# A change to a kernel

A Trainium2 kernel in Tile for eight cores. Each change is traced through the code before it is run; then its result is given, and at the end why.

## The inputs

From the reference program:

~~~python
kernel_name = 'mk_adj_resnorm_d2_adj_r2_251bb5'
~~~

The reference program's inputs, by name, type and shape, before any split over the cores:

~~~text
x: bfloat16 [64, 128, 256]
adj: bfloat16 [64, 128, 128]
L0_gnn_W: bfloat16 [256, 512]
L1_gnn_W1: bfloat16 [512, 256]
L1_gnn_b1: bfloat16 [512]
L1_gnn_gamma: bfloat16 [512]
L1_gnn_beta: bfloat16 [512]
L1_gnn_W2: bfloat16 [256, 512]
L1_gnn_b2: bfloat16 [256]
~~~

## The kernel

This version passes the check below.

~~~python
import concourse.bass as bass
import concourse.tile as tile
from concourse import mybir
from concourse.libnrt import (
    PhysicalAddress,
    get_dma_mask_from_physical,
    logical_to_physical_core_id,
)
BF = mybir.dt.bfloat16
F32 = mybir.dt.float32
ALU = mybir.AluOpType
ACTF = mybir.ActivationFunctionType
AX = mybir.AxisListType
NG = 8
R = 4
GP = 2
P = 128
def input_shard_spec():
    ax = ("core_a", "core_b", "hbm")
    return {"x": (ax, None, None), "adj": (ax, None, None)}
def route(arm):
    rank = arm.logical % 8
    zero = logical_to_physical_core_id(arm.logical - rank, arm.node_id_4, trn_type="TRN2")
    pa = PhysicalAddress.from_phys(zero)
    mask = 0
    if rank:
        mask = get_dma_mask_from_physical(arm.pa.phys, zero)
    return rank, pa, mask
def kernel(tc, ins, outs):
    nc = tc.nc
    x, adj = ins["x"], ins["adj"]
    W, W1, W2 = ins["L0_gnn_W"], ins["L1_gnn_W1"], ins["L1_gnn_W2"]
    b1, gam, bet, b2 = ins["L1_gnn_b1"], ins["L1_gnn_gamma"], ins["L1_gnn_beta"], ins["L1_gnn_b2"]
    out = outs[0]
    V, S, T, G = nc.vector, nc.scalar, nc.tensor, nc.gpsimd
    PO, AC = "pool", "act"
    with (
        tc.sbuf_pool(name="const", bufs=1) as cp,
        tc.sbuf_pool(name="work", bufs=2) as wp,
        tc.psum_pool(name="p3", bufs=3) as p3,
        tc.psum_pool(name="p1", bufs=1) as p1,
    ):
        a_sb = cp.tile([P, NG, P], BF, name="a_sb")
        x_sb = cp.tile([P, NG, 256], BF, name="x_sb")
        w_sb = cp.tile([P, 2, 512], BF, name="w_sb")
        w1_sb = cp.tile([P, 4, 256], BF, name="w1_sb")
        w2_sb = cp.tile([P, 2, 512], BF, name="w2_sb")
        rows = cp.tile([1, 3, 512], BF, name="rows")
        pr = cp.tile([P, NG, P], BF, name="pr")
        qb2 = cp.tile([P, 256], BF, name="qb2")
        ones = cp.tile([P, 256], BF, name="ones")
        V.memset(ones[:], 1.0)
        G.memset(qb2[:], 0.0)
        ar = adj[:, :, :].rearrange("g i j -> i g j")
        xr = x[:, :, :].rearrange("g n f -> n g f")
        nc.sync.dma_start(out=a_sb[:, 0:4], in_=ar[:, 0:4])
        nc.scalar.dma_start(out=x_sb[:, 0:2], in_=xr[:, 0:2])
        nc.sync.dma_start(out=w_sb[:], in_=W[:, :].rearrange("(k p) f -> p k f", p=P))
        nc.scalar.dma_start(out=w1_sb[:], in_=W1[:, :].rearrange("(k p) f -> p k f", p=P))
        nc.sync.dma_start(out=a_sb[:, 4:8], in_=ar[:, 4:8])
        nc.scalar.dma_start(out=w2_sb[:], in_=W2[:, :].rearrange("(k p) f -> p k f", p=P))
        nc.sync.dma_start(out=rows[0:1, 0], in_=b1[:].unsqueeze(0))
        nc.sync.dma_start(out=rows[0:1, 1], in_=gam[:].unsqueeze(0))
        nc.sync.dma_start(out=rows[0:1, 2], in_=bet[:].unsqueeze(0))
        nc.sync.dma_start(out=x_sb[:, 2:4], in_=xr[:, 2:4])
        nc.sync.dma_start(out=x_sb[:, 4:8], in_=xr[:, 4:8])
        nc.sync.dma_start(out=qb2[1:2, :], in_=b2[:].unsqueeze(0))
        act0 = cp.tile([P, 1], F32, name="act0")
        S.activation(act0[:], ones[:, 0:1], ACTF.Sqrt)
        eps = cp.tile([P, 1], F32, name="eps")
        V.memset(eps[:], 1e-5)
        ident = cp.tile([P, P], BF, name="ident")
        G.memset(ident[:], 0.0)
        G.affine_select(out=ident[:], in_=ident[:], compare_op=ALU.not_equal, fill=1.0,
                        base=0, pattern=[[-1, P]], channel_multiplier=1)
        rhs = cp.tile([P, NG, 2, P], BF, name="rhs")
        G.tensor_copy(rhs[:, :, 0], ident[:].unsqueeze(1).broadcast_to([P, NG, P]))
        hhb = [cp.tile([P, 4, GP, 130], BF, name=f"hh{i}") for i in range(3)]
        for t_ in hhb:
            V.memset(t_[:, :, :, 128:129], 1.0 / 512)
        V.memset(pr[:], 0.0)
        G.memset(pr[0:2], 1.0)
        def ps(tag, shape, dt=F32):
            return (p3 if tag == "a" else p1).tile(shape, dt, tag=tag, name="ps_" + tag)
        def warm(n):
            w_ = ps("st", [P, 256])
            for _ in range(n):
                T.matmul(w_[:], ones[:, 0:P], ones[:], start=True, stop=True)
        def bc(ap, k):
            return ap.unsqueeze(2).broadcast_to([P, 4, k])
        h = cp.tile([P, NG, P], BF, name="h")
        hT = cp.tile([P, NG, P], BF, name="hTm")
        hTB = cp.tile([P, NG, P], BF, name="hTB")
        hTD = cp.tile([P, NG, P], BF, name="hTD")
        pT = cp.tile([P, NG, P], BF, name="pT")
        D_ = [dict(), dict()]
        def n_deg(q):
            gs = slice(q * 4, q * 4 + 4)
            D_[q]["deg"] = deg = cp.tile([P, 4], F32, name=f"deg{q}")
            V.tensor_reduce(deg[:], a_sb[:, gs], axis=AX.X, op=ALU.add)
            V.tensor_scalar(h[:, gs], a_sb[:, gs], 0.0, None, ALU.not_equal)
            V.tensor_scalar_max(deg[:], deg[:], 1e-6)
            V.reciprocal(deg[:], deg[:])
        def n_an(q, eng):
            deg = D_[q]["deg"]
            D_[q]["an"] = an = cp.tile([P, 4, P], BF, name=f"an{q}")
            if eng == PO:
                G.tensor_tensor(an[:], a_sb[:, q * 4:q * 4 + 4], bc(deg[:], P), ALU.mult)
            else:
                for g in range(4):
                    V.tensor_scalar_mul(an[:, g], a_sb[:, q * 4 + g], deg[:, g:g + 1])
        def n_tr(q, tag):
            an = D_[q]["an"]
            tp = ps(tag, [P, 4, P], BF)
            for g in range(4):
                T.transpose(tp[:, g], an[:, g], ident[:])
            S.copy(rhs[:, q * 4:q * 4 + 4, 1], tp[:])
        def c_w(q, tag):
            D_[q]["sp"] = sp = ps(tag, [P, 32])
            for g in range(4):
                T.matmul(sp[:, g:g + 1], a_sb[0:1, q * 4 + g, :], ones[0:1, 0:1], start=True, stop=True)
            D_[q]["wc"] = wcol = cp.tile([P, 4], BF, name=f"wcol{q}")
            V.tensor_copy(wcol[:], sp[:, 0:4])
            V.tensor_scalar(hT[:, q * 4:q * 4 + 4], rhs[:, q * 4:q * 4 + 4, 1], 0.0, None, ALU.not_equal)
        def c_d(q):
            sp, wcol = D_[q]["sp"], D_[q]["wc"]
            for g in range(4):
                T.matmul(sp[:, 16 + g:17 + g], h[:, q * 4 + g], ones[:, 0:1], start=True, stop=True)
                T.matmul(sp[:, 20 + g:21 + g], hT[:, q * 4 + g], wcol[:, g:g + 1], start=True, stop=True)
            d = sp[:, 16:24]
            dm = cp.tile([P, 8], F32, name=f"dm{q}")
            V.tensor_scalar_max(dm[:], d, 1e-30)
            V.reciprocal(dm[:], dm[:])
            D_[q]["dr"] = dr = cp.tile([P, 8], F32, name=f"dr{q}")
            V.scalar_tensor_tensor(dr[:], d, 0.0, dm[:], ALU.is_gt, ALU.mult)
            gs = slice(q * 4, q * 4 + 4)
            G.tensor_tensor(hTB[:, gs], hT[:, gs], bc(dr[:, 0:4], P), ALU.mult)
        def c_h(q, eng, tag):
            dr = D_[q]["dr"]
            gs = slice(q * 4, q * 4 + 4)
            hD = cp.tile([P, 4, P], BF, name=f"hD{q}")
            if eng == PO:
                G.tensor_tensor(hD[:], h[:, gs], bc(dr[:, 4:8], P), ALU.mult)
            else:
                for g in range(4):
                    V.tensor_scalar_mul(hD[:, g], h[:, q * 4 + g], dr[:, 4 + g:5 + g])
            D_[q]["tp2"] = tp2 = ps(tag, [P, 4, P], BF)
            for g in range(4):
                T.transpose(tp2[:, g], hD[:, g], ident[:])
            S.copy(hTD[:, gs], tp2[:])
        def c_p(q, tag):
            pps = ps(tag, [P, 4, P])
            for g in range(4):
                T.matmul(pps[:, g], hTB[:, q * 4 + g], hTD[:, q * 4 + g], start=True, stop=True)
            S.copy(pT[:, q * 4:q * 4 + 4], pps[:])
        def c_r(q, tag):
            rps = ps(tag, [1, 512])
            T.matmul(rps[:], ones[:, 0:1], pT[:, q * 4:q * 4 + 4], start=True, stop=True)
            S.copy(pr[0:1, q * 4:q * 4 + 4], rps[:])
        wT = cp.tile([P, 4, 256], BF, name="wT")
        w1T = cp.tile([P, 2, 512], BF, name="w1T")
        w2T = cp.tile([P, 4, 256], BF, name="w2T")
        w2cT = cp.tile([P, 4, 256], BF, name="w2cT")
        cols = cp.tile([P, 12], F32, name="cols")
        colb = cp.tile([P, 8], BF, name="colb")
        m1 = cp.tile([P, 4], F32, name="m1")
        m1b = cp.tile([P, 4], BF, name="m1b")
        def prep_w(half, tag):
            tp = ps(tag, [P, 2, 2, P], BF)
            for k in range(2):
                for o in range(2):
                    kk = 2 * half + k
                    T.transpose(tp[:, k, o], w_sb[:, o, kk * P:(kk + 1) * P], ident[:])
            S.copy(wT[:, 2 * half:2 * half + 2], tp[:])
        def prep_m1():
            V.tensor_reduce(m1[:], w1_sb[:], axis=AX.X, op=ALU.add)
            V.tensor_scalar(m1b[:], m1[:], -1.0 / 256, None, ALU.mult)
        def prep_w1(k, tag, eng):
            tp = ps(tag, [P, 4, P])
            for j in range(4):
                T.matmul(tp[:, j], w1_sb[:, j, k * P:(k + 1) * P], ident[:], start=True, stop=False)
                T.matmul(tp[:, j], m1b[:, j:j + 1].broadcast_to([P, P]), ident[:], start=False, stop=True)
            if eng == AC:
                S.copy(w1T[:, k], tp[:])
            else:
                V.tensor_copy(w1T[:, k], tp[:])
        def prep_cols(tag):
            sp = ps(tag, [P, 32])
            for k in range(3):
                for j in range(4):
                    T.matmul(sp[:, 4 * k + j:4 * k + j + 1], rows[0:1, k, j * P:(j + 1) * P], ones[0:1, 0:1],
                             start=True, stop=True)
            V.tensor_copy(cols[:], sp[:, 0:12])
            V.tensor_scalar(colb[:, 0:4], cols[:, 4:8], 1.0 / 512, None, ALU.mult)
            V.tensor_copy(colb[:, 4:8], cols[:, 8:12])
        def prep_w2a(tag):
            tp = ps(tag, [P, 4, 2, P], BF)
            for j in range(4):
                for o in range(2):
                    T.transpose(tp[:, j, o], w2_sb[:, o, j * P:(j + 1) * P], ident[:])
            S.copy(w2T[:], tp[:])
        def prep_w2b(tag, tag2):
            mps = ps(tag, [P, 256])
            for j in range(4):
                T.matmul(mps[:], colb[:, j:j + 1].broadcast_to([P, P]), w2T[:, j], start=(j == 0), stop=(j == 3))
            qps = ps(tag2, [1, 256])
            for j in range(4):
                T.matmul(qps[:], colb[:, 4 + j:5 + j], w2T[:, j], start=(j == 0), stop=(j == 3))
            S.copy(qb2[0:1, :], qps[:])
            for j in range(4):
                V.scalar_tensor_tensor(w2cT[:, j], w2T[:, j], cols[:, 4 + j:5 + j], mps[:], ALU.mult, ALU.subtract)
        mine = cp.tile([P, R, GP * 256], BF, name="mine")
        recv = cp.tile([P, 7, R, GP * 256], BF, name="recv")
        st_ = [dict() for _ in range(R)]
        def A(r):
            d = st_[r]
            d["catT"] = catT = wp.tile([P, GP, 2, 2, P], BF, name="catT")
            for i in range(GP):
                g = r * GP + i
                c_ = ps("a", [P, 2, 256])
                for k in range(2):
                    T.matmul(c_[:, k], x_sb[:, g, k * P:(k + 1) * P], rhs[:, g], start=True, stop=True)
                S.copy(catT[:, i], c_[:])
        def B(r):
            d = st_[r]
            catT = d["catT"]
            o_ = ps("b", [P, GP, 256])
            for i in range(GP):
                for c in range(4):
                    T.matmul(o_[:, i], catT[:, i, c % 2, c // 2], wT[:, c], start=(c == 0), stop=(c == 3))
            d["rr"] = rr = wp.tile([P, GP, 256], BF, name="rr")
            V.scalar_tensor_tensor(rr[:], o_[:], 0.0, x_sb[:, r * GP:(r + 1) * GP], ALU.max, ALU.add)
            d["s6"] = wp.tile([P, GP, 6], F32, name="s6")
        def B_bn(r, i):
            V.bn_stats(st_[r]["s6"][:, i], st_[r]["rr"][:, i])
        def B_sq(r):
            d = st_[r]
            mv = wp.tile([P, GP, 2], F32, name="mv")
            for i in range(GP):
                V.bn_aggr(mv[:, i], d["s6"][:, i])
            d["rs"] = rs = wp.tile([P, GP], F32, name="rs")
            S.activation(rs[:], mv[:, :, 1], ACTF.Sqrt, bias=eps[:])
        def B_p(r):
            d = st_[r]
            rs = d["rs"]
            V.reciprocal(rs[:], rs[:])
            d["pT1"] = pT1 = wp.tile([P, GP, P], BF, name="pT1")
            for i in range(GP):
                V.tensor_scalar_mul(pT1[:, i], pT[:, r * GP + i], rs[:, i:i + 1])
            d["dg"] = dg = wp.tile([P, GP, P], BF, name="dg")
            for i in range(GP):
                G.tensor_scalar(dg[:, i], ident[:], rs[:, i:i + 1], 2.0, ALU.mult, ALU.mult)
        def C(r):
            d = st_[r]
            u_ = ps("c", [P, 2, GP, P])
            for i in range(GP):
                for k in range(2):
                    T.matmul(u_[:, k, i], d["rr"][:, i, k * P:(k + 1) * P], d["pT1"][:, i], start=True, stop=True)
            d["uT"] = uT = wp.tile([P, 2, GP * P], BF, name="uT")
            S.copy(uT[:], u_[:])
        def Dm(r):
            d = st_[r]
            d["h_"] = []
            for j2 in range(2):
                h_ = ps("a", [P, 2, GP * P])
                for jj in range(2):
                    j = j2 * 2 + jj
                    for k in range(2):
                        T.matmul(h_[:, jj], w1T[:, k, j * P:(j + 1) * P], d["uT"][:, k], start=(k == 0), stop=(k == 1))
                d["h_"].append(h_)
        def De(r, j, eng):
            d = st_[r]
            hh = hhb[r % 3]
            src = d["h_"][j // 2][:, j % 2].rearrange("p (i n) -> p i n", i=GP)
            if eng == AC:
                S.activation(hh[:, j, :, 0:P], src, ACTF.Relu, bias=cols[:, j:j + 1])
            else:
                V.tensor_scalar(hh[:, j, :, 0:P], src, cols[:, j:j + 1], 0.0, ALU.add, ALU.max)
        def E(r):
            d = st_[r]
            hh = hhb[r % 3]
            d["g_"] = g_ = ps("c", [P, GP, 130])
            for i in range(GP):
                for j in range(4):
                    T.matmul(g_[:, i, 0:129], hh[:, j, i, 0:P], hh[:, j, i, 0:129], start=(j == 0), stop=(j == 3))
            d["v_"] = v_ = ps("v", [P, GP, 256])
            for i in range(GP):
                for j in range(4):
                    T.matmul(v_[:, i], hh[:, j, i, 0:P], w2cT[:, j], start=(j == 0), stop=(j == 3))
        def E_s(r):
            d = st_[r]
            g_ = d["g_"]
            s2 = wp.tile([P, GP], F32, name="s2")
            junk = wp.tile([P, GP, P], BF, name="junk")
            for i in range(GP):
                V.scalar_tensor_tensor(junk[:, i], g_[:, i, 0:P], 1.0 / 512, ident[:], ALU.mult, ALU.mult,
                                       accum_out=s2[:, i:i + 1])
            nv = wp.tile([P, GP], F32, name="nv")
            for i in range(GP):
                V.scalar_tensor_tensor(nv[:, i:i + 1], g_[:, i, 128:129], g_[:, i, 128:129], s2[:, i:i + 1],
                                       ALU.mult, ALU.subtract)
            V.tensor_scalar(nv[:], nv[:], -1.0, 0.0, ALU.mult, ALU.max)
            d["rs2"] = rs2 = wp.tile([P, GP], F32, name="rs2")
            S.activation(rs2[:], nv[:], ACTF.Sqrt, bias=eps[:])
        def E_v(r):
            d = st_[r]
            d["v"] = v = wp.tile([P, GP, 256], BF, name="v")
            S.copy(v[:], d["v_"][:])
        def E_p(r):
            d = st_[r]
            rs2 = d["rs2"]
            V.reciprocal(rs2[:], rs2[:])
            d["pT2"] = pT2 = wp.tile([P, GP, P], BF, name="pT2")
            for i in range(GP):
                V.tensor_scalar_mul(pT2[:, i], pT[:, r * GP + i], rs2[:, i:i + 1])
        def F(r):
            d = st_[r]
            d["y_"] = y_ = ps("y", [P, GP, 256])
            for i in range(GP):
                T.matmul(y_[:, i], d["dg"][:, i], d["rr"][:, i], start=True, stop=False)
                T.matmul(y_[:, i], pr[:, r * GP + i], qb2[:], start=False, stop=False)
                T.matmul(y_[:, i], d["pT2"][:, i], d["v"][:, i], start=False, stop=True)
        def F_s(r):
            d = st_[r]
            y_ = d["y_"]
            s6 = wp.tile([P, GP, 6], F32, name="s6f")
            d["mv"] = mv = wp.tile([P, GP, 2], F32, name="mvf")
            for i in range(GP):
                V.bn_stats(s6[:, i], y_[:, i])
            for i in range(GP):
                V.bn_aggr(mv[:, i], s6[:, i])
            d["rf"] = rf = wp.tile([P, GP], F32, name="rf")
            S.activation(rf[:], mv[:, :, 1], ACTF.Sqrt, bias=eps[:])
        def F_n(r):
            d = st_[r]
            rf = d["rf"]
            V.reciprocal(rf[:], rf[:])
            d["nm"] = nm = wp.tile([P, GP], F32, name="nm")
            V.scalar_tensor_tensor(nm[:], d["mv"][:, :, 0], -1.0, rf[:], ALU.mult, ALU.mult)
        def F_o(r):
            d = st_[r]
            for i in range(GP):
                S.activation(mine[:, r, i * 256:(i + 1) * 256], d["y_"][:, i], ACTF.Identity,
                             bias=d["nm"][:, i:i + 1], scale=d["rf"][:, i:i + 1])
        orr = out[:, :, :].rearrange("(s r i) n f -> n s r i f", s=8, r=R)
        ET = mybir.EngineType
        with tc.collective(replica_groups=[list(range(8))], shared_outs=[recv[:]], sems=R) as cc:
            with tc.manual_schedule(engines={ET.PE, ET.Activation, ET.DVE, ET.Pool}):
                warm(16)
                n_deg(0)
                n_an(0, AC)
                prep_w(0, "b")
                n_tr(0, "c")
                prep_w(1, "v")
                n_deg(1)
                A(0)
                c_w(0, "st")
                n_an(1, PO)
                c_d(0)
                B(0)
                c_h(0, AC, "y")
                prep_m1()
                prep_w2a("v")
                c_p(0, "c")
                B_bn(0, 0)
                B_bn(0, 1)
                B_sq(0)
                A(1)
                prep_w1(0, "y", AC)
                prep_w1(1, "st", AC)
                B_p(0)
                prep_cols("st")
                C(0)
                prep_w2b("v", "y")
                n_tr(1, "st")
                for r in range(R):
                    if r > 0:
                        C(r)
                        F(r - 1)
                        F_s(r - 1)
                    if r < R - 1:
                        B(r + 1)
                    if r > 0:
                        F_n(r - 1)
                    Dm(r)
                    De(r, 0, AC)
                    De(r, 1, AC)
                    if r > 0:
                        F_o(r - 1)
                    if r < R - 1:
                        B_bn(r + 1, 0)
                    De(r, 2, "dve")
                    De(r, 3, "dve")
                    if r == 0:
                        c_w(1, "st")
                    if r < R - 1:
                        B_bn(r + 1, 1)
                    if r < R - 2:
                        A(r + 2)
                    E(r)
                    if r < R - 1:
                        B_sq(r + 1)
                    if r == 0:
                        c_d(1)
                    E_s(r)
                    if r < R - 1:
                        B_p(r + 1)
                    E_v(r)
                    E_p(r)
                    if r == 0:
                        c_r(0, "st")
                        c_h(1, PO, "st")
                        c_p(1, "st")
                    if r == 1:
                        c_r(1, "st")
                F(R - 1)
                F_s(R - 1)
                F_n(R - 1)
                F_o(R - 1)
            for arm in tc.SwitchCoreId([mybir.EngineType.Pool, mybir.EngineType.SP], n=256):
                rank, pa, mask = route(arm)
                if rank:
                    for r in range(R):
                        cc.remote_dma(recv[:, rank - 1, r], mine[:, r], remote_sem=cc.sems[r],
                                      pid=pa.pnc, routing_id=pa.rid, dma_engine_mask=mask)
                else:
                    cc.wait_entry_barrier(synchronizes=[])
                    n = 0
                    for k in range(1, 8):
                        src = logical_to_physical_core_id(arm.logical + k, arm.node_id_4, trn_type="TRN2")
                        n += bin(get_dma_mask_from_physical(src, arm.pa.phys)).count("1")
                    for r in range(R):
                        nc.sync.dma_start(out=orr[:, 0, r], in_=mine[:, r].rearrange("p (i f) -> p i f", i=GP))
                        cc.wait_inc(cc.sems[r], n, acquire=[recv[:, :, r]])
                        for i in range(GP):
                            nc.sync.dma_start(out=orr[:, 1:8, r, i], in_=recv[:, :, r, i * 256:(i + 1) * 256])
~~~

## The check

Each version is built for the chip and then run in the instruction-level simulator with its race detector on. The run must end, and the outputs must be finite and agree with the reference within bounds. A version can fail by a data race, a semaphore race, a deadlock, NaN or inf, wrong values, a read of memory that it has not written, or a refusal by the build. The simulator fills memory that was never written with NaN and refuses most reads of bytes that still belong to an earlier tile. Tile gives a tile its slot at its first write; tiles of one tag take their slots in the order in which the code first writes them, while other ready work may be reordered; a deadlock over slots is found when the kernel is built.

## Change 1, to the kernel above

~~~diff
--- before.py
+++ after.py
@@ -12,7 +12,8 @@
 ACTF = mybir.ActivationFunctionType
 AX = mybir.AxisListType
 NG = 8
-R = 4
+ROUNDS = [(0,), (1, 2), (3, 4), (5, 6), (7,)]
+R = len(ROUNDS)
 GP = 2
 P = 128
 def input_shard_spec():
@@ -209,140 +210,169 @@
             S.copy(qb2[0:1, :], qps[:])
             for j in range(4):
                 V.scalar_tensor_tensor(w2cT[:, j], w2T[:, j], cols[:, 4 + j:5 + j], mps[:], ALU.mult, ALU.subtract)
-        mine = cp.tile([P, R, GP * 256], BF, name="mine")
-        recv = cp.tile([P, 7, R, GP * 256], BF, name="recv")
+        mine = cp.tile([P, NG, 256], BF, name="mine")
+        recv = cp.tile([P, 7, NG, 256], BF, name="recv")
         st_ = [dict() for _ in range(R)]
         def A(r):
             d = st_[r]
             d["catT"] = catT = wp.tile([P, GP, 2, 2, P], BF, name="catT")
-            for i in range(GP):
-                g = r * GP + i
+            for i, g in enumerate(ROUNDS[r]):
                 c_ = ps("a", [P, 2, 256])
                 for k in range(2):
                     T.matmul(c_[:, k], x_sb[:, g, k * P:(k + 1) * P], rhs[:, g], start=True, stop=True)
                 S.copy(catT[:, i], c_[:])
         def B(r):
             d = st_[r]
+            gs = ROUNDS[r]
             catT = d["catT"]
             o_ = ps("b", [P, GP, 256])
-            for i in range(GP):
+            for i in range(len(gs)):
                 for c in range(4):
                     T.matmul(o_[:, i], catT[:, i, c % 2, c // 2], wT[:, c], start=(c == 0), stop=(c == 3))
             d["rr"] = rr = wp.tile([P, GP, 256], BF, name="rr")
-            V.scalar_tensor_tensor(rr[:], o_[:], 0.0, x_sb[:, r * GP:(r + 1) * GP], ALU.max, ALU.add)
+            n = len(gs)
+            V.scalar_tensor_tensor(rr[:, 0:n], o_[:, 0:n], 0.0, x_sb[:, gs[0]:gs[0] + n], ALU.max, ALU.add)
             d["s6"] = wp.tile([P, GP, 6], F32, name="s6")
         def B_bn(r, i):
-            V.bn_stats(st_[r]["s6"][:, i], st_[r]["rr"][:, i])
+            if i < len(ROUNDS[r]):
+                V.bn_stats(st_[r]["s6"][:, i], st_[r]["rr"][:, i])
         def B_sq(r):
             d = st_[r]
+            n = len(ROUNDS[r])
             mv = wp.tile([P, GP, 2], F32, name="mv")
-            for i in range(GP):
+            for i in range(n):
                 V.bn_aggr(mv[:, i], d["s6"][:, i])
             d["rs"] = rs = wp.tile([P, GP], F32, name="rs")
-            S.activation(rs[:], mv[:, :, 1], ACTF.Sqrt, bias=eps[:])
-        def B_p(r):
-            d = st_[r]
+            S.activation(rs[:, 0:n], mv[:, 0:n, 1], ACTF.Sqrt, bias=eps[:])
+        def B_p(r, eng=PO):
+            d = st_[r]
+            gs = ROUNDS[r]
+            n = len(gs)
             rs = d["rs"]
-            V.reciprocal(rs[:], rs[:])
+            V.reciprocal(rs[:, 0:n], rs[:, 0:n])
             d["pT1"] = pT1 = wp.tile([P, GP, P], BF, name="pT1")
-            for i in range(GP):
-                V.tensor_scalar_mul(pT1[:, i], pT[:, r * GP + i], rs[:, i:i + 1])
+            for i, g in enumerate(gs):
+                V.tensor_scalar_mul(pT1[:, i], pT[:, g], rs[:, i:i + 1])
             d["dg"] = dg = wp.tile([P, GP, P], BF, name="dg")
-            for i in range(GP):
+            for i in range(n):
                 G.tensor_scalar(dg[:, i], ident[:], rs[:, i:i + 1], 2.0, ALU.mult, ALU.mult)
         def C(r):
             d = st_[r]
+            n = len(ROUNDS[r])
             u_ = ps("c", [P, 2, GP, P])
-            for i in range(GP):
+            for i in range(n):
                 for k in range(2):
                     T.matmul(u_[:, k, i], d["rr"][:, i, k * P:(k + 1) * P], d["pT1"][:, i], start=True, stop=True)
-            d["uT"] = uT = wp.tile([P, 2, GP * P], BF, name="uT")
-            S.copy(uT[:], u_[:])
+            d["uT"] = uT = wp.tile([P, 2, GP, P], BF, name="uT")
+            S.copy(uT[:, :, 0:n], u_[:, :, 0:n])
         def Dm(r):
             d = st_[r]
+            n = len(ROUNDS[r])
             d["h_"] = []
             for j2 in range(2):
-                h_ = ps("a", [P, 2, GP * P])
+                h_ = ps("a", [P, 2, GP, P])
                 for jj in range(2):
                     j = j2 * 2 + jj
                     for k in range(2):
-                        T.matmul(h_[:, jj], w1T[:, k, j * P:(j + 1) * P], d["uT"][:, k], start=(k == 0), stop=(k == 1))
+                        T.matmul(h_[:, jj, 0:n], w1T[:, k, j * P:(j + 1) * P], d["uT"][:, k, 0:n],
+                                 start=(k == 0), stop=(k == 1))
                 d["h_"].append(h_)
         def De(r, j, eng):
             d = st_[r]
-            hh = hhb[r % 3]
-            src = d["h_"][j // 2][:, j % 2].rearrange("p (i n) -> p i n", i=GP)
+            n = len(ROUNDS[r])
+            o, i = hhb[r % 3][:, j, 0:n, 0:P], d["h_"][j // 2][:, j % 2, 0:n]
             if eng == AC:
-                S.activation(hh[:, j, :, 0:P], src, ACTF.Relu, bias=cols[:, j:j + 1])
+                S.activation(o, i, ACTF.Relu, bias=cols[:, j:j + 1])
             else:
-                V.tensor_scalar(hh[:, j, :, 0:P], src, cols[:, j:j + 1], 0.0, ALU.add, ALU.max)
+                V.tensor_scalar(o, i, cols[:, j:j + 1], 0.0, ALU.add, ALU.max)
         def E(r):
             d = st_[r]
+            n = len(ROUNDS[r])
             hh = hhb[r % 3]
             d["g_"] = g_ = ps("c", [P, GP, 130])
-            for i in range(GP):
+            d["v_"] = v_ = ps("v", [P, GP, 256])
+            def mv(i, j):
+                T.matmul(v_[:, i], hh[:, j, i, 0:P], w2cT[:, j], start=(j == 0), stop=(j == 3))
+            for j in range(4):
+                for i in range(n):
+                    T.matmul(g_[:, i, 0:129], hh[:, j, i, 0:P], hh[:, j, i, 0:129],
+                                 start=(j == 0 and i == 0), stop=(j == 3 and i == n - 1))
+                if j < 2:
+                    mv(0, j)
+            mv(0, 2)
+            mv(0, 3)
+            if n > 1:
                 for j in range(4):
-                    T.matmul(g_[:, i, 0:129], hh[:, j, i, 0:P], hh[:, j, i, 0:129], start=(j == 0), stop=(j == 3))
-            d["v_"] = v_ = ps("v", [P, GP, 256])
-            for i in range(GP):
-                for j in range(4):
-                    T.matmul(v_[:, i], hh[:, j, i, 0:P], w2cT[:, j], start=(j == 0), stop=(j == 3))
+                    mv(1, j)
+        def E_g(r, i):
+            d = st_[r]
+            if i == 0:
+                d["s2"] = wp.tile([P, GP], F32, name="s2")
+                d["junk"] = wp.tile([P, GP, P], BF, name="junk")
+            if i < len(ROUNDS[r]):
+                V.scalar_tensor_tensor(d["junk"][:, i], d["g_"][:, i, 0:P], 1.0 / 512, ident[:], ALU.mult, ALU.mult,
+                                       accum_out=d["s2"][:, i:i + 1])
         def E_s(r):
             d = st_[r]
-            g_ = d["g_"]
-            s2 = wp.tile([P, GP], F32, name="s2")
-            junk = wp.tile([P, GP, P], BF, name="junk")
-            for i in range(GP):
-                V.scalar_tensor_tensor(junk[:, i], g_[:, i, 0:P], 1.0 / 512, ident[:], ALU.mult, ALU.mult,
-                                       accum_out=s2[:, i:i + 1])
+            n = len(ROUNDS[r])
+            g_, s2 = d["g_"], d["s2"]
             nv = wp.tile([P, GP], F32, name="nv")
-            for i in range(GP):
+            for i in range(n):
                 V.scalar_tensor_tensor(nv[:, i:i + 1], g_[:, i, 128:129], g_[:, i, 128:129], s2[:, i:i + 1],
                                        ALU.mult, ALU.subtract)
-            V.tensor_scalar(nv[:], nv[:], -1.0, 0.0, ALU.mult, ALU.max)
+            V.tensor_scalar(nv[:, 0:n], nv[:, 0:n], -1.0, 0.0, ALU.mult, ALU.max)
             d["rs2"] = rs2 = wp.tile([P, GP], F32, name="rs2")
-            S.activation(rs2[:], nv[:], ACTF.Sqrt, bias=eps[:])
+            S.activation(rs2[:, 0:n], nv[:, 0:n], ACTF.Sqrt, bias=eps[:])
         def E_v(r):
             d = st_[r]
+            n = len(ROUNDS[r])
             d["v"] = v = wp.tile([P, GP, 256], BF, name="v")
-            S.copy(v[:], d["v_"][:])
+            S.copy(v[:, 0:n], d["v_"][:, 0:n])
         def E_p(r):
             d = st_[r]
+            gs = ROUNDS[r]
+            n = len(gs)
             rs2 = d["rs2"]
-            V.reciprocal(rs2[:], rs2[:])
+            V.reciprocal(rs2[:, 0:n], rs2[:, 0:n])
             d["pT2"] = pT2 = wp.tile([P, GP, P], BF, name="pT2")
-            for i in range(GP):
-                V.tensor_scalar_mul(pT2[:, i], pT[:, r * GP + i], rs2[:, i:i + 1])
+            for i, g in enumerate(gs):
+                V.tensor_scalar_mul(pT2[:, i], pT[:, g], rs2[:, i:i + 1])
+        def F0(r):
+            d = st_[r]
+            d["y_"] = y_ = ps("y", [P, GP, 256])
+            for i, g in enumerate(ROUNDS[r]):
+                T.matmul(y_[:, i], d["dg"][:, i], d["rr"][:, i], start=(i == 0), stop=False)
+                T.matmul(y_[:, i], pr[:, g], qb2[:], start=False, stop=False)
         def F(r):
             d = st_[r]
-            d["y_"] = y_ = ps("y", [P, GP, 256])
-            for i in range(GP):
-                T.matmul(y_[:, i], d["dg"][:, i], d["rr"][:, i], start=True, stop=False)
-                T.matmul(y_[:, i], pr[:, r * GP + i], qb2[:], start=False, stop=False)
-                T.matmul(y_[:, i], d["pT2"][:, i], d["v"][:, i], start=False, stop=True)
+            n = len(ROUNDS[r])
+            for i in range(n):
+                T.matmul(d["y_"][:, i], d["pT2"][:, i], d["v"][:, i], start=False, stop=(i == n - 1))
         def F_s(r):
             d = st_[r]
+            n = len(ROUNDS[r])
             y_ = d["y_"]
             s6 = wp.tile([P, GP, 6], F32, name="s6f")
             d["mv"] = mv = wp.tile([P, GP, 2], F32, name="mvf")
-            for i in range(GP):
+            for i in range(n):
                 V.bn_stats(s6[:, i], y_[:, i])
-            for i in range(GP):
+            for i in range(n):
                 V.bn_aggr(mv[:, i], s6[:, i])
             d["rf"] = rf = wp.tile([P, GP], F32, name="rf")
-            S.activation(rf[:], mv[:, :, 1], ACTF.Sqrt, bias=eps[:])
+            S.activation(rf[:, 0:n], mv[:, 0:n, 1], ACTF.Sqrt, bias=eps[:])
         def F_n(r):
             d = st_[r]
+            n = len(ROUNDS[r])
             rf = d["rf"]
-            V.reciprocal(rf[:], rf[:])
+            V.reciprocal(rf[:, 0:n], rf[:, 0:n])
             d["nm"] = nm = wp.tile([P, GP], F32, name="nm")
-            V.scalar_tensor_tensor(nm[:], d["mv"][:, :, 0], -1.0, rf[:], ALU.mult, ALU.mult)
+            V.scalar_tensor_tensor(nm[:, 0:n], d["mv"][:, 0:n, 0], -1.0, rf[:, 0:n], ALU.mult, ALU.mult)
         def F_o(r):
             d = st_[r]
-            for i in range(GP):
-                S.activation(mine[:, r, i * 256:(i + 1) * 256], d["y_"][:, i], ACTF.Identity,
+            for i, g in enumerate(ROUNDS[r]):
+                S.activation(mine[:, g], d["y_"][:, i], ACTF.Identity,
                              bias=d["nm"][:, i:i + 1], scale=d["rf"][:, i:i + 1])
-        orr = out[:, :, :].rearrange("(s r i) n f -> n s r i f", s=8, r=R)
+        orr = out[:, :, :].rearrange("(s g) n f -> n s g f", s=8)
         ET = mybir.EngineType
         with tc.collective(replica_groups=[list(range(8))], shared_outs=[recv[:]], sems=R) as cc:
             with tc.manual_schedule(engines={ET.PE, ET.Activation, ET.DVE, ET.Pool}):
@@ -352,27 +382,26 @@
                 prep_w(0, "b")
                 n_tr(0, "c")
                 prep_w(1, "v")
-                n_deg(1)
+                prep_m1()
                 A(0)
                 c_w(0, "st")
-                n_an(1, PO)
+                prep_w1(0, "y", AC)
                 c_d(0)
                 B(0)
-                c_h(0, AC, "y")
-                prep_m1()
-                prep_w2a("v")
-                c_p(0, "c")
+                c_h(0, AC, "c")
+                prep_w1(1, "v", AC)
                 B_bn(0, 0)
-                B_bn(0, 1)
                 B_sq(0)
-                A(1)
-                prep_w1(0, "y", AC)
-                prep_w1(1, "st", AC)
+                c_p(0, "st")
+                prep_w2a("y")
                 B_p(0)
+                n_deg(1)
                 prep_cols("st")
                 C(0)
+                A(1)
+                n_an(1, PO)
                 prep_w2b("v", "y")
-                n_tr(1, "st")
+                c_r(0, "st")
                 for r in range(R):
                     if r > 0:
                         C(r)
@@ -385,32 +414,35 @@
                     Dm(r)
                     De(r, 0, AC)
                     De(r, 1, AC)
+                    if r == 0:
+                        n_tr(1, "st")
+                    if r < R - 1:
+                        B_bn(r + 1, 0)
+                    De(r, 2, AC)
+                    De(r, 3, "dve")
+                    if r == 1:
+                        c_h(1, PO, "st")
+                        c_p(1, "st")
                     if r > 0:
                         F_o(r - 1)
                     if r < R - 1:
-                        B_bn(r + 1, 0)
-                    De(r, 2, "dve")
-                    De(r, 3, "dve")
-                    if r == 0:
-                        c_w(1, "st")
-                    if r < R - 1:
                         B_bn(r + 1, 1)
+                    F0(r)
                     if r < R - 2:
                         A(r + 2)
                     E(r)
                     if r < R - 1:
                         B_sq(r + 1)
-                    if r == 0:
-                        c_d(1)
-                    E_s(r)
+                    E_g(r, 0)
                     if r < R - 1:
                         B_p(r + 1)
+                    E_g(r, 1)
+                    E_s(r)
                     E_v(r)
                     E_p(r)
                     if r == 0:
-                        c_r(0, "st")
-                        c_h(1, PO, "st")
-                        c_p(1, "st")
+                        c_w(1, "st")
+                        c_d(1)
                     if r == 1:
                         c_r(1, "st")
                 F(R - 1)
@@ -420,8 +452,9 @@
             for arm in tc.SwitchCoreId([mybir.EngineType.Pool, mybir.EngineType.SP], n=256):
                 rank, pa, mask = route(arm)
                 if rank:
-                    for r in range(R):
-                        cc.remote_dma(recv[:, rank - 1, r], mine[:, r], remote_sem=cc.sems[r],
+                    for r, gs in enumerate(ROUNDS):
+                        sl = slice(gs[0], gs[-1] + 1)
+                        cc.remote_dma(recv[:, rank - 1, sl], mine[:, sl], remote_sem=cc.sems[r],
                                       pid=pa.pnc, routing_id=pa.rid, dma_engine_mask=mask)
                 else:
                     cc.wait_entry_barrier(synchronizes=[])
@@ -429,8 +462,9 @@
                     for k in range(1, 8):
                         src = logical_to_physical_core_id(arm.logical + k, arm.node_id_4, trn_type="TRN2")
                         n += bin(get_dma_mask_from_physical(src, arm.pa.phys)).count("1")
-                    for r in range(R):
-                        nc.sync.dma_start(out=orr[:, 0, r], in_=mine[:, r].rearrange("p (i f) -> p i f", i=GP))
-                        cc.wait_inc(cc.sems[r], n, acquire=[recv[:, :, r]])
-                        for i in range(GP):
-                            nc.sync.dma_start(out=orr[:, 1:8, r, i], in_=recv[:, :, r, i * 256:(i + 1) * 256])
+                    for r, gs in enumerate(ROUNDS):
+                        sl = slice(gs[0], gs[-1] + 1)
+                        nc.sync.dma_start(out=orr[:, 0, sl], in_=mine[:, sl])
+                        cc.wait_inc(cc.sems[r], n, acquire=[recv[:, :, sl]])
+                        for g in gs:
+                            nc.sync.dma_start(out=orr[:, 1:8, g], in_=recv[:, :, g])
~~~

### Trace

1. The diff, in order.
 - `ROUNDS` splits 8 graphs as (0), (1,2), (3,4), (5,6), (7); `R` goes from 4 to 5.
 - `mine` and `recv` are indexed by graph: [P,8,256] and [P,7,8,256].
 - A, B, B_bn, B_sq, B_p, C, Dm, De and the F stages run over `n = len(ROUNDS[r])` and slice tiles to 0:n. `uT` and `h_` become 4-D.
 - E interleaves `g_` (tag "c") and `v_` (tag "v") matmuls and changes the start/stop flags of `g_`.
 - E_g is split out of E_s (`s2`, `junk`).
 - F is split into F0 (two matmuls per graph) and F (the last one), in tag "y".
 - The prologue is reordered and gets new tags; c_r(0) moves there.
 - In the loop, n_tr(1), c_w(1), c_d(1), c_h(1), c_p(1), F_o and F0 are placed anew; De(2) moves to ACT.
 - The collective uses 5 semaphores and slices of graphs; `orr` becomes "n s g f".

2. Sizes. `recv` is 7·8·256·2 = 28672 bytes per partition, as 7·4·512·2 was; `mine` stays 4096. PSUM keeps three banks for "a" and one each for b, c, v, y and st, which is 8. `g_` is 2·130·4 = 1040 bytes; `v_` and `y_` are 2048. Each fits one bank.

3. Does E's single start on `g_` lose a partial sum? For n=2 the PE order is j=0,i=0 (start), j=0,i=1 (no start), then j=1 and so on. The Trainium skill's PSUM page states that a starting matmul clears the bits of the whole 2 KiB bank over the written quadrants, and that a matmul without it overwrites where the bit is clear. Columns 130 to 258 (i=1) are therefore overwritten at j=0 and added to at j=1..3. Columns 0 to 128 have their bits set by the first matmul and accumulate. No later start lands in that bank before the reads. With n=1, start is j=0 and stop is j=3. The interleaving is exactly the case that two starts would have broken, and `start=(j == 0 and i == 0)` avoids it.

4. `v_`: mv(0,0..3) are all issued before mv(1,0), whose start clears bits but not data. Graph 0's sum is complete by then, so its data stay. For n=1, mv(1,·) is skipped and E_v copies only `[:, 0:n]`.

5. F0 and F on `y_`. For n=2: dg·rr for i=0 with start, pr·qb2 adds, then i=1 without start overwrites cleared columns, pr·qb2 adds. F(r), a round later, adds pT2·v to both with no start. Does another "y" tile take the bank in between? The order in round r is F(r-1), F_s(r-1), F_n(r-1), F_o(r-1), then `F0(r)`. After it the next "y" write is F(r) itself, on the same tile. The prologue's "y" tiles (prep_w1(0), prep_w2a, qps) all have their readers before F0(0). F_o(r-1) precedes F0(r) in the code, so no slot cycle arises.

6. Tag "st": warm; c_w(0) holds `sp` until c_d(0), and only prep_w1(0,"y") lies between. Then c_p(0), prep_cols, c_r(0), n_tr(1), c_w(1) directly followed by c_d(1), then c_h(1), c_p(1) and c_r(1). No foreign "st" tile falls inside a live interval.

7. Tag "c": n_tr(0), tp2 of c_h(0), C(0), E(0), C(1), and so on. `g_` of E(r) is last read in E_s(r), before C(r+1). Tag "v": prep_w(1), prep_w1(1), mps, then E; mps is read by the w2cT loop before E(0), and `v_` by E_v. Tag "b": prep_w(0), then `o_`, read at once into `rr`.

8. Tag "a", three slots: A(0) one, A(1) two, Dm(0) two, A(2) two, Dm(1) two, A(3) two, Dm(2) two, A(4) one, Dm(3) two, Dm(4) two. Each tile's readers (the catT copies or De) come earlier in the code than the allocation that recycles its slot. A(2) follows all four De(0), so PE waits only on ACT and DVE work that is ahead of it in their queues.

9. Are inputs ready under the new split? A(1) reads rhs of graphs 1,2, written by n_tr(0). A(2) reads graphs 3,4 in round 0; `n_tr(1, "st")` stands earlier in that round, and its `an` comes from n_an(1) after n_deg(1). B_p(2), in round 1, reads pT[:,3] and pT[:,4]; `c_p(1, "st")` precedes it there and c_h(1) precedes that. c_d(1) at the end of round 0 has h from n_deg(1) and hT from c_w(1). F0(0) and F0(1) read pr rows 0, 1 and 2 after c_r(0); F0(2) reads 3 and 4, with c_r(1) at the end of round 1.

10. Prologue reads: prep_w1(0) needs m1b, and prep_m1 now precedes it. B_p(0) needs pT[:,0], and c_p(0) precedes it. prep_w2b needs colb and w2T, from prep_cols and prep_w2a, both before. `qb2[0:1]` is copied before F0(0). cols precedes De(0,0).

11. Is a half-filled tile read when n=1, in rounds 0 and 4? rr, o_, rs, mv, nv, rs2, v, rf and nm are read through 0:n or an index below n. C writes u_[:, :, 0] and copies `u_[:, :, 0:n]`. Dm writes h_[:, jj, 0:1] from uT[:, k, 0:1]; De writes hh graph 0 only, and E reads hh only at i<n. Column 128 comes from the initial memset on all three buffers. B_bn(r,1) and E_g(r,1) return without an instruction. F0 reads dg, and F reads pT2 and v, at i=0 only. No NaN source shows.

12. Work slots, two each: rr(r+1) is written in round r and replaces rr(r-1), last read in F0(r-1). catT(r+2) replaces catT(r), read by B(r) in round r-1. dg(r+1) replaces dg(r-1), read in F0(r-1). s2 and junk are first written at E_g(r,0), after E_s(r-2). hhb[0] is reused in round 3, long after E(0), and tracked.

13. Engines: Pool's tensor_scalar on dg and tensor_tensor touch SBUF only. DVE's E_g takes `g_` from PSUM and `ident` from SBUF, one PSUM tensor as before. E_s's nv reads `g_[:, i, 128:129]` twice (tensor and pointer scalar); pointer scalars do not count toward that limit. The local `def mv` in E shadows nothing used there. B_p's `eng` is unused.

14. Collective: round r sends n·256 columns per partition, contiguous in both tensors, to sems[r]; seven senders and the same `n` per semaphore, one transfer per sender per round. The five slices 0:1, 1:3, 3:5, 5:7, 7:8 cover 0..7 once. `acquire=[recv[:, :, sl]]` covers the graphs read next. `orr[:, 0, sl]` is [128,n,256], matching mine[:, sl]; out index s·8+g equals the old s·8+2r+i. How remote_dma counts its increments is not printed; the mask on which `n` rests is unchanged.

15. Weighing: no fault was found. The riskiest new accesses are the start-free second columns in `g_` and `y_`, closed by the whole-bank clear of the first matmul and by F_o(r-1) standing before F0(r). The forecast is that it passes.

Verdict before the run: it passes the check (chance of passing: 87 in 100).

### Result

The version passed the check.

## Why change 1 passed

A near version read memory that it had not written, or went out of bounds:

~~~text
concourse.bass_interp.WorkerFailure: Worker process crashed during simulation: 1 (exit code 1), 2 (exit code 1), 3 (exit code 1), 4 (exit code 1), 5 (exit code 1), 6 (exit code 1), 7 (exit code 1), 8 (exit code 1)
Worker 1 raised RuntimeError: Attempt to read data for sbuf tensor pT_152 (id: 26) accessed memory that's uninitialized
(The other workers' errors are in this exception's `raised`, and on stderr.)
~~~

From that version to this one:

~~~diff
--- before.py
+++ after.py
@@ -421,4 +421,7 @@
                     De(r, 2, AC)
                     De(r, 3, "dve")
+                    if r == 1:
+                        c_h(1, PO, "st")
+                        c_p(1, "st")
                     if r > 0:
                         F_o(r - 1)
@@ -442,6 +445,4 @@
                         c_d(1)
                     if r == 1:
-                        c_h(1, PO, "st")
-                        c_p(1, "st")
                         c_r(1, "st")
                 F(R - 1)
~~~

The near version broke at the grouping of graphs 3 and 4 into one round. `pT[:,0:4]` comes from `c_p(0, "st")` and `pT[:,4:8]` from `c_p(1, "st")`. With `ROUNDS[2] = (3, 4)`, `B_p(2)` is called in round 1, after `E(1)`, and runs `V.tensor_scalar_mul(pT1[:, i], pT[:, g], rs[:, i:i + 1])` for g=3 and g=4. Graph 4 needs the second half already in round 1.

Here `if r == 1: c_h(1, PO, "st")` and `c_p(1, "st")` stand after `De(r, 3, "dve")`, ahead of `B_p(r + 1)`. The copy into `pT[:, 4:8]` is therefore traced first, and Tile orders the read behind it.

The near version has the same two calls at the end of round 1, after `B_p(2)`. The read of `pT[:,4]` then has no earlier writer. Its message names an uninitialized read of `pT_152`; it does not print the instruction, but by the code `B_p(2)` is the only reader of `pT[:, 4:8]` that stands ahead of `c_p(1, "st")` there; `c_r(1, "st")` follows it, and `E_p(1)` reads graphs 1 and 2. The rule comes from the code and the message: program order decides which write a read depends on.

The shared accumulation flags hold by the zero-region rule of the Trainium skill's PSUM page: one start clears the whole bank's bits, and the columns of the round's second graph (i=1) overwrite first, then add.

On a chip. No chip run of this version is shown, and a pass in the simulator leaves that open.

The trace in hindsight. The forecast was right. Step 9 decided it: it names `pT[:,3]` and `pT[:,4]` as read by `B_p(2)` in round 1 and finds `c_p(1, "st")` ahead of it, which is the near version's fault. Step 15 ranked the start-free columns as riskiest instead; the near version's run points at the `pT` read. Step 14 rested on unprinted counting by `remote_dma`; the pass settles, for the simulator, that five semaphores each reach `n`. It also bears out, for the simulator, what the trace says of half-filled tiles (step 11) and of the "y" bank (step 5).

To carry over. When a change regroups work across the boundary of a tensor produced in halves, find for each round the highest index it reads and check that the producing call stands earlier in the code than that round's earliest reader, including readers called one round ahead.
